# A change to a kernel

A Trainium2 kernel in Tile for eight cores. Each change is traced through the code before it is run; then its result is given, and at the end why.

## The inputs

From the reference program:

~~~python
kernel_name = 'mk_xattn_ffn_d1_seqx_r4_f7578e'
~~~

The reference program's inputs, by name, type and shape, before any split over the cores:

~~~text
x: bfloat16 [4, 512, 512]
ctx_2048: bfloat16 [4, 512, 512]
L0_ffn_Wg: bfloat16 [512, 4]
L0_ffn_bg: bfloat16 [4]
L0_ffn_W1: bfloat16 [4, 512, 2048]
L0_ffn_W2: bfloat16 [4, 2048, 512]
~~~

## The kernel

This version passes the check below. Lines that stand in the diff are not repeated here, as marked.

~~~python
import concourse.bass as bass
import concourse.tile as tile
from concourse import mybir
from concourse.libnrt import PhysicalAddress, get_dma_mask_from_physical, logical_to_physical_core_id
F32 = mybir.dt.float32
BF = mybir.dt.bfloat16
ALU = mybir.AluOpType
ACT = mybir.ActivationFunctionType
AX = mybir.AxisListType
GROUPS = [list(range(8))]
def input_shard_spec():
    rows = (("core_a", "core_b"), "hbm", None)
    return {
        "x": rows,
        "ctx_2048": rows,
        "L0_ffn_W1": (("core_a", "core_b"), None, None),
        "L0_ffn_W2": (("core_a", "core_b"), None, None),
    }
N_ENG = 8
def root_of(arm):
    first = arm.logical - arm.logical % 8
    phys = logical_to_physical_core_id(first, arm.node_id_4)
    pa = PhysicalAddress.from_phys(phys)
    mask, left = 0, get_dma_mask_from_physical(arm.pa.phys, phys)
    for e in reversed(range(16)):
        if (left >> e) & 1 and mask.bit_count() < N_ENG:
            mask |= 1 << e
    return pa, mask
def kernel(tc, ins, outs):
    nc = tc.nc
    x, ctx = ins["x"], ins["ctx_2048"]
    wg, bg, w1, w2 = ins["L0_ffn_Wg"], ins["L0_ffn_bg"], ins["L0_ffn_W1"], ins["L0_ffn_W2"]
    out = outs[0]
    V, S, G, T = nc.vector, nc.scalar, nc.gpsimd, nc.tensor
    pid = V.partition_id()
    pid_all = nc.partition_id()
    with tc.sbuf_pool(name="const", bufs=1) as cp, \
# ... lines 38 to 128 stand in the diff
                        hs = slice(64 * h, 64 * h + 64)
# ... lines 130 to 326 stand in the diff
                                           op0=ALU.mult, op1=ALU.add)
                    cand = wp.tile([128, 1], F32, name="cand")
                    V.scalar_tensor_tensor(out=cand[:], in0=cnt[:], scalar=step, in1=pre[:], op0=ALU.mult, op1=ALU.add)
                lo = wp.tile([128, 1], F32, name="lo")
                V.scalar_tensor_tensor(out=lo[:], in0=cnt[:], scalar=step, in1=lom[:], op0=ALU.mult, op1=ALU.add)
            xe = cp.tile([128, 17, 2], BF, name="xe")
            V.memset(xe[:, 16, :], 0.0)
            V.tensor_scalar(out=xe[:, 0:16, 0], in0=stk[:], scalar1=-2 * H, scalar2=lo[:], op0=ALU.add, op1=ALU.is_ge)
            V.scalar_tensor_tensor(out=xe[:, 0:16, 1], in0=stk[:], scalar=lo[:], in1=xe[:, 0:16, 0],
                                   op0=ALU.is_ge, op1=ALU.subtract)
            pp = ps.tile([128, 17, 2], F32, name="pp", tag="sm")
            T.matmul(pp[:], lhsT=tri[:], rhs=xe[:], start=True, stop=False)
# ... lines 339 to 345 stand in the diff
            V.scalar_tensor_tensor(out=u1[:], in0=pp[:, 0:16, 0], scalar=-1000.0, in1=xe[:, 0:16, 0], op0=ALU.add, op1=ALU.mult)
            u2 = wp.tile([128, 16], F32, name="u2")
            V.scalar_tensor_tensor(out=u2[:], in0=pp[:, 0:16, 1], scalar=ngt[:], in1=xe[:, 0:16, 1], op0=ALU.add, op1=ALU.mult)
            mine = cp.tile([128, 16], F32, name="mine")
            V.scalar_tensor_tensor(out=mine[:], in0=u1[:], scalar=744.0, in1=u2[:], op0=ALU.add, op1=ALU.add)
            slb = cp.tile([128, 16], BF, name="slb")
            V.tensor_scalar(out=slb[:], in0=mine[:], scalar1=256.0, scalar2=None, op0=ALU.min)
            n3 = cc.remote_dma_broadcast_einops(slall[:], slb[:], remote_sem=cc.sems[2], repeat="R p f -> S p R f")
            cc.wait_inc(cc.sems[2], n3, acquire=[slall[:]])
        oh = cp.tile([128, 16, 256], BF, name="oh")
        for c in range(16):
            V.tensor_scalar(out=oh[:, c, :], in0=iotaH[:], scalar1=mine[:, c:c + 1], scalar2=None, op0=ALU.is_equal)
        xs = cp.tile([128, 4, 256], BF, name="xs")
        dp = [pb.tile([128, 2, 512], F32, name=f"dp{i}", tag="big") for i in range(2)]
        for c in range(16):
            for d in range(4):
                T.matmul(dp[d // 2][:, d % 2, 0:256], lhsT=xall[:, c // 2, c % 2, 128 * d:128 * d + 128], rhs=oh[:, c, :],
                         start=(c == 0), stop=(c == 15))
        V.tensor_copy(out=xs[:, 0:2, :], in_=dp[0][:, :, 0:256])
        S.copy(out=xs[:, 2:4, :], in_=dp[1][:, :, 0:256])
        slo = wp.tile([128, 4, 2], BF, name="slo")
        V.tensor_copy(out=slo[:], in_=slall[:].rearrange("p (e h) c -> p e h c", h=2)[:, :, 0, bass.ds(pid * 2, 2)])
        pbf = wp.tile([128, 4, 2], BF, name="pbf")
        V.tensor_scalar(out=pbf[:], in0=s8s[:].rearrange("p t e -> p e t"), scalar1=-8.0, scalar2=None, op0=ALU.add)
        srow = cp.tile([128, 4, 256], BF, name="srow")
        prow = cp.tile([128, 4, 256], BF, name="prow")
        for src, dst in ((slo, srow), (pbf, prow)):
            bp = pb.tile([128, 2, 512], F32, name="bp", tag="big")
            bv = bp[:].rearrange("p a (b c) -> p (a b) c", b=2)
            for e in range(4):
                for t in range(2):
                    T.matmul(bv[:, e, 128 * t:128 * t + 128], lhsT=src[:, e, t:t + 1].broadcast_to([128, 128]), rhs=idb[:],
                             start=True, stop=True)
            V.tensor_copy(out=dst[:], in_=bv)
        comb = cp.tile([128, 16, 256], BF, name="comb")
        for c in range(16):
            e, k = c // 4, c % 4
            V.scalar_tensor_tensor(out=comb[:, c, :], in0=srow[:, e, :], scalar=iotap[:, k:k + 1], in1=prow[:, e, :],
                                   op0=ALU.is_equal, op1=ALU.mult)
        hT = cp.tile([128, 16, 256], BF, name="hT")
        for g in range(8):
            hp = ps.tile([128, 2, 256], F32, name="hp", tag="sm")
            for i in range(2):
                ht = 128 * (2 * g + i)
                for k in range(4):
                    T.matmul(hp[:, i, :], lhsT=w1s[:, k, ht:ht + 128], rhs=xs[:, k, :], start=(k == 0), stop=(k == 3))
            S.activation(out=hT[:, 2 * g:2 * g + 2, :], in_=hp[:], func=ACT.Gelu)
        ov2 = out[:, :, :].flatten().rearrange("(r t p d) -> p r t d", r=8, t=2, p=128)
        yh = [cp.tile([128, 2, 256], BF, name=f"y{h}") for h in range(2)]
        yall = [cp.tile([128, 8, 2, 256], BF, name=f"yall{h}") for h in range(2)]
        fo = [cp.tile([128, 256], BF, name=f"fo{i}") for i in range(4)]
        oall = [cp.tile([128, 8, 256], BF, name=f"oall{i}") for i in range(4)]
        with tc.collective(replica_groups=GROUPS, sems=6,
                           shared_outs=[yall[0][:], yall[1][:]] + [o[:] for o in oall]) as cc:
            for h in range(2):
                yp = ps.tile([128, 2, 256], F32, name="yp", tag="sm")
                for s in range(2):
                    for k in range(16):
                        T.matmul(yp[:, s, :], lhsT=hT[:, k, 128 * s:128 * s + 128],
                                 rhs=w2s[:, k, 256 * h:256 * h + 256], start=(k == 0), stop=(k == 15))
                V.tensor_copy(out=yh[h][:], in_=yp[:])
                n = cc.remote_dma_broadcast_einops(yall[h][:], yh[h][:], remote_sem=cc.sems[h], repeat="R p t f -> S p R t f")
                cc.wait_inc(cc.sems[h], n, acquire=[yall[h][:]])
            for h in range(2):
                for t in range(2):
                    op = ps.tile([128, 256], F32, name="op", tag="sm")
                    for c in range(16):
                        T.matmul(op[:], lhsT=comb[:, c, 128 * t:128 * t + 128], rhs=yall[h][:, c // 2, c % 2, :],
                                 start=(c == 0), stop=(c == 15))
                    V.tensor_tensor(out=fo[2 * h + t][:], in0=op[:], in1=x1[:, t, 256 * h:256 * h + 256], op=ALU.add)
# ... lines 416 to 429 stand in the diff
~~~

## The check

Each version is built for the chip and then run in the instruction-level simulator with its race detector on. The run must end, and the outputs must be finite and agree with the reference within bounds. A version can fail by a data race, a semaphore race, a deadlock, NaN or inf, wrong values, a read of memory that it has not written, or a refusal by the build. The simulator fills memory that was never written with NaN and refuses most reads of bytes that still belong to an earlier tile. Tile gives a tile its slot at its first write; tiles of one tag take their slots in the order in which the code first writes them, while other ready work may be reordered; a deadlock over slots is found when the kernel is built.

## Change 1, to the kernel above

~~~diff
--- before.py
+++ after.py
@@ -38,91 +38,174 @@
          tc.sbuf_pool(name="work", bufs=2) as wp, \
          tc.psum_pool(name="pb", bufs=3) as pb, \
          tc.psum_pool(name="ps", bufs=2) as ps:
-        xt = [cp.tile([128, 512], BF, name=f"xt{t}") for t in range(2)]
-        ct = [cp.tile([128, 512], BF, name=f"ct{t}") for t in range(2)]
-        for t in range(2):
-            nc.sync.dma_start(out=xt[t][:], in_=x[0, 128 * t:128 * t + 128, :])
-            nc.sync.dma_start(out=ct[t][:], in_=ctx[0, 128 * t:128 * t + 128, :])
-        diff = cp.tile([128, 128], F32, name="diff")
-        G.iota(diff[:], pattern=[[1, 128]], base=0, channel_multiplier=-1, allow_small_or_imprecise_dtypes=True)
-        eps = cp.tile([128, 1], F32, name="eps")
-        V.memset(eps[:], 1e-5)
-        lb = cp.tile([128, 1], F32, name="lb")
-        V.memset(lb[:], 0.34657359027997264 * 30)
-        l5 = cp.tile([128, 1], F32, name="l5")
-        V.memset(l5[:], 0.34657359027997264 * 30 + 1.6094379124341003)
-        tiny = cp.tile([128, 1], F32, name="tiny")
-        V.memset(tiny[:], 1e-30)
-        bd64 = cp.tile([128, 128], BF, name="bd64")
-        V.memset(bd64[:], 0.0)
-        for g in range(2):
-            V.memset(bd64[64 * g:64 * g + 64, 64 * g:64 * g + 64], 1.0)
-        zero = cp.tile([128, 512], BF, name="zero")
-        V.memset(zero[:], 0.0)
-        S.preload_act_table_set("natural_log_exp_and_others")
-        idb = cp.tile([128, 128], BF, name="idb")
-        V.tensor_scalar(out=idb[:], in0=diff[:], scalar1=0.0, scalar2=None, op0=ALU.is_equal)
-        def warm(tile, n):
-            for _ in range(n):
-                T.matmul(tile[:, 0, :], lhsT=zero[:, 0:128], rhs=zero[:], start=True, stop=True)
-        kn = [cp.tile([128, 512], BF, name=f"kn{t}") for t in range(2)]
-        qn = [cp.tile([128, 512], BF, name=f"qn{t}") for t in range(2)]
-        vT = cp.tile([128, 4, 4, 65], BF, name="vT")
-        G.memset(vT[:, :, :, 64:65], 1.0)
-        xT = cp.tile([128, 4, 256], BF, name="xT")
-        def unit(src, sq, dst, bias, floor):
-            ss = ps.tile([128, 512], F32, name="ss", tag="sm")
-            T.matmul(ss[:], lhsT=bd64[:], rhs=sq[:], start=True, stop=True)
-            ln = wp.tile([128, 512], F32, name="ln")
-            S.activation(out=ln[:], in_=ss[:], func=ACT.Ln, scale=float(2.0 ** 30), bias=tiny[:])
-            rn = wp.tile([128, 512], F32, name="rn")
-            S.activation(out=rn[:], in_=ln[:], func=ACT.Exp, scale=-0.5, bias=bias[:])
-            V.scalar_tensor_tensor(out=dst[:], in0=rn[:], scalar=floor, in1=src[:], op0=ALU.min, op1=ALU.mult)
-        def trans(src, t, first):
-            tp = ps.tile([128, 4, 128], BF, name="tp", tag="sm")
+        ET = mybir.EngineType
+        with tc.manual_schedule(engines={ET.PE, ET.Activation, ET.DVE, ET.Pool}):
+            xt = [cp.tile([128, 512], BF, name=f"xt{t}") for t in range(2)]
+            ct = [cp.tile([128, 512], BF, name=f"ct{t}") for t in range(2)]
+            for t in range(2):
+                nc.sync.dma_start(out=xt[t][:], in_=x[0, 128 * t:128 * t + 128, :])
+                nc.sync.dma_start(out=ct[t][:], in_=ctx[0, 128 * t:128 * t + 128, :])
+            wgb = cp.tile([128, 4, 4], BF, name="wgb")
+            nc.sync.dma_start(out=wgb[:], in_=wg.rearrange("(k p) e -> p k e", p=128))
+            bgb = cp.tile([128, 4], BF, name="bgb")
+            nc.sync.dma_start(out=bgb[:], in_=bg[None, :].broadcast_to([128, 4]))
+            w1s = cp.tile([128, 4, 2048], BF, name="w1s")
+            w2s = cp.tile([128, 16, 512], BF, name="w2s")
             for k in range(4):
-                T.transpose(tp[:, k, :], src[:, 128 * k:128 * k + 128], idb[:])
-            if first:
+                nc.sync.dma_start(out=w1s[:, k, :], in_=w1[0, 128 * k:128 * (k + 1), :])
+            for k in range(4):
+                nc.sync.dma_start(
+                    out=w2s[:, 4 * k:4 * k + 4, :],
+                    in_=w2[0, 512 * k:512 * (k + 1), :].rearrange("(k p) d -> p k d", p=128))
+            S.preload_act_table_set("natural_log_exp_and_others")
+            zero = cp.tile([128, 512], BF, name="zero")
+            V.memset(zero[:], 0.0)
+            eps = cp.tile([128, 1], F32, name="eps")
+            V.memset(eps[:], 1e-5)
+            tiny = cp.tile([128, 1], F32, name="tiny")
+            V.memset(tiny[:], 1e-30)
+            bd64 = cp.tile([128, 128], BF, name="bd64")
+            V.memset(bd64[:], 0.0)
+            for g in range(2):
+                V.memset(bd64[64 * g:64 * g + 64, 64 * g:64 * g + 64], 1.0)
+            lb = cp.tile([128, 1], F32, name="lb")
+            V.memset(lb[:], 0.34657359027997264 * 30)
+            l5 = cp.tile([128, 1], F32, name="l5")
+            V.memset(l5[:], 0.34657359027997264 * 30 + 1.6094379124341003)
+            c64 = cp.tile([128, 128], BF, name="c64")
+            V.memset(c64[:], 1.0 / 64)
+            oneb = cp.tile([128, 128], BF, name="oneb")
+            V.memset(oneb[:], 1.0)
+            diff = cp.tile([128, 128], F32, name="diff")
+            G.iota(diff[:], pattern=[[1, 128]], base=0, channel_multiplier=-1, allow_small_or_imprecise_dtypes=True)
+            idb = cp.tile([128, 128], BF, name="idb")
+            G.tensor_scalar(out=idb[:], in0=diff[:], scalar1=0.0, scalar2=None, op0=ALU.is_equal)
+            vT = cp.tile([128, 4, 4, 65], BF, name="vT")
+            G.memset(vT[:, :, :, 64:65], 1.0)
+            idf = cp.tile([128, 128], F32, name="idf")
+            G.tensor_scalar(out=idf[:], in0=diff[:], scalar1=0.0, scalar2=None, op0=ALU.is_equal)
+            iota = cp.tile([128, 512], BF, name="iota")
+            G.iota(iota[:], pattern=[[1, 512]], base=-256, channel_multiplier=0, allow_small_or_imprecise_dtypes=True)
+            cidx = cp.tile([128, 1], F32, name="cidx")
+            G.iota(cidx[:], pattern=[[0, 1]], base=0, channel_multiplier=1, allow_small_or_imprecise_dtypes=True)
+            iotap = cp.tile([128, 4], F32, name="iotap")
+            G.iota(iotap[:], pattern=[[128, 4]], base=-256, channel_multiplier=1, allow_small_or_imprecise_dtypes=True)
+            tri = cp.tile([128, 128], BF, name="tri")
+            G.tensor_scalar(out=tri[:], in0=diff[:], scalar1=0.5, scalar2=None, op0=ALU.is_gt)
+            h3 = cp.tile([128, 2, 4, 4], BF, name="h3")
+            ntri = cp.tile([128, 4, 4], F32, name="ntri")
+            sel4 = cp.tile([32, 2, 4], F32, name="sel4")
+            selb = cp.tile([32, 2, 4], F32, name="selb")
+            iotan = cp.tile([128, 128], BF, name="iotan")
+            def pool_consts():
+                G.memset(h3[:], 0.0)
+                G.memset(ntri[:], 0.0)
+                for i in range(1, 4):
+                    G.memset(ntri[:, i, 0:i], -1e-30)
+                G.iota(sel4[:], pattern=[[-16, 2], [-4, 4]], base=0, channel_multiplier=1, allow_small_or_imprecise_dtypes=True)
+                G.tensor_scalar(out=selb[:], in0=sel4[:], scalar1=-0.5, scalar2=None, op0=ALU.is_gt)
+                G.tensor_scalar(out=sel4[:], in0=sel4[:], scalar1=3.5, scalar2=None, op0=ALU.is_lt)
+                G.tensor_tensor(out=selb[:], in0=selb[:], in1=sel4[:], op=ALU.mult)
+                G.tensor_scalar(out=iotan[:], in0=iota[:, 256:384], scalar1=1.0 / 128, scalar2=None, op0=ALU.mult)
+            def tile_of(shape, dt, name):
+                return cp.tile(shape, dt, name=name)
+            kn = [tile_of([128, 512], BF, f"kn{t}") for t in range(2)]
+            qn = [tile_of([128, 512], BF, f"qn{t}") for t in range(2)]
+            xT = tile_of([128, 4, 256], BF, "xT")
+            st1 = [tile_of([128, 6], F32, f"st1{t}") for t in range(2)]
+            mv1 = [tile_of([128, 2], F32, f"mv1{t}") for t in range(2)]
+            rs1 = [tile_of([128, 1], F32, f"rs1{t}") for t in range(2)]
+            sqk = [tile_of([128, 512], BF, f"sqk{t}") for t in range(2)]
+            sqq = [tile_of([128, 512], BF, f"sqq{t}") for t in range(2)]
+            q0 = [tile_of([128, 512], F32, f"q0{t}") for t in range(2)]
+            lns = [tile_of([128, 512], F32, f"ln{i}") for i in range(2)]
+            rk = [tile_of([128, 512], F32, f"rk{t}") for t in range(2)]
+            rq = [tile_of([128, 512], F32, f"rq{t}") for t in range(2)]
+            negm = tile_of([128, 2, 4, 2], BF, "negm")
+            att = [tile_of([128, 2, 128], F32, f"att{u}") for u in range(4)]
+            x1 = tile_of([128, 2, 512], F32, "x1")
+            xn = tile_of([128, 2, 512], BF, "xn")
+            lg = tile_of([128, 2, 4], F32, "lg")
+            st2 = tile_of([128, 2, 2, 6], F32, "st2")
+            mv2 = tile_of([128, 2, 2], F32, "mv2")
+            rs2 = tile_of([128, 2], F32, "rs2")
+            mk = tile_of([128, 2], BF, "mk")
+            lpx = tile_of([128, 2, 4], F32, "lpx")
+            lx = [tile_of([128, 4], F32, f"lx{t}") for t in range(2)]
+            iotaH = tile_of([128, 256], BF, "iotaH")
+            sel = tile_of([32, 2], BF, "sel")
+            wgc = tile_of([128, 4, 4], F32, "wgc")
+            wg3 = tile_of([128, 4, 3, 4], BF, "wg3")
+            wgr = tile_of([128, 4, 4], F32, "wgr")
+            cm = tile_of([128, 2, 4, 128], BF, "cm")
+            wbar = tile_of([128, 1, 4], F32, "wbar")
+            bgf = tile_of([128, 4], F32, "bgf")
+            s8s = tile_of([128, 2, 4], F32, "s8s")
+            pay = tile_of([32, 128], BF, "pay")
+            cpay = tile_of([128, 4], BF, "cpay")
+            lom0 = tile_of([128, 1], F32, "lom0")
+            def warm(tile, n, on):
+                m = on.shape[-1]
+                for _ in range(n):
+                    T.matmul(tile[0:m, 0, :], lhsT=on, rhs=zero[:], start=True, stop=True)
+            def pse(shape, name, dt=F32):
+                return ps.tile(shape, dt, name=name, tag="sm")
+            def big(shape, name):
+                return pb.tile(shape, F32, name=name, tag="big")
+            def bn(t):
+                V.bn_stats(out=st1[t][:], in_=xt[t][:])
+                V.bn_aggr(out=mv1[t][:], in_=st1[t][:])
+            def rstd(t):
+                S.activation(out=rs1[t][:], in_=mv1[t][:, 1:2], func=ACT.Ln, bias=eps[:])
+                S.activation(out=rs1[t][:], in_=rs1[t][:], func=ACT.Exp, scale=-0.5)
+            def sums(sq, name):
+                ss = pse([128, 512], name)
+                T.matmul(ss[:], lhsT=bd64[:], rhs=sq[:], start=True, stop=True)
+                return ss
+            def ln_of(i, ss):
+                S.activation(out=lns[i][:], in_=ss[:], func=ACT.Ln, scale=float(2.0 ** 30), bias=tiny[:])
+            def exp_of(i, dst, bias):
+                S.activation(out=dst[:], in_=lns[i][:], func=ACT.Exp, scale=-0.5, bias=bias[:])
+            def center(E, t):
+                E.tensor_scalar(out=q0[t][:], in0=xt[t][:], scalar1=mv1[t][:, 0:1], scalar2=rs1[t][:], op0=ALU.subtract, op1=ALU.mult)
+            def kfin(t):
+                V.scalar_tensor_tensor(out=kn[t][:], in0=rk[t][:], scalar=1e12, in1=ct[t][:], op0=ALU.min, op1=ALU.mult)
+            def qfin(t):
+                V.scalar_tensor_tensor(out=qn[t][:], in0=rq[t][:], scalar=5e12, in1=q0[t][:], op0=ALU.min, op1=ALU.mult)
+            def trans(src, name):
+                tp = pse([128, 4, 128], name, BF)
+                for k in range(4):
+                    T.transpose(tp[:, k, :], src[:, 128 * k:128 * k + 128], idb[:])
+                return tp
+            def v_evac(t, tp):
                 V.tensor_copy(out=vT[:, :, 2 * t:2 * t + 2, 0:64], in_=tp[:].rearrange("p k (h d) -> p k h d", h=2))
-            else:
-                V.tensor_copy(out=xT[:, :, 128 * t:128 * t + 128], in_=tp[:])
-        def prologue(t):
-            sqk = wp.tile([128, 512], BF, name="sqk")
-            V.tensor_tensor(out=sqk[:], in0=ct[t][:], in1=ct[t][:], op=ALU.mult)
-            st1 = wp.tile([128, 6], F32, name="st1")
-            mv1 = wp.tile([128, 2], F32, name="mv1")
-            V.bn_stats(out=st1[:], in_=xt[t][:])
-            V.bn_aggr(out=mv1[:], in_=st1[:])
-            rs1 = wp.tile([128, 1], F32, name="rs1")
-            S.activation(out=rs1[:], in_=mv1[:, 1:2], func=ACT.Ln, bias=eps[:])
-            S.activation(out=rs1[:], in_=rs1[:], func=ACT.Exp, scale=-0.5)
-            q0 = wp.tile([128, 512], F32, name="q0")
-            V.tensor_scalar(out=q0[:], in0=xt[t][:], scalar1=mv1[:, 0:1], scalar2=rs1[:], op0=ALU.subtract, op1=ALU.mult)
-            unit(ct[t], sqk, kn[t], lb, 1e12)
-            sqq = wp.tile([128, 512], BF, name="sqq")
-            S.activation(out=sqq[:], in_=q0[:], func=ACT.Square)
-            unit(q0, sqq, qn[t], l5, 5e12)
-        negm = cp.tile([128, 2, 4, 2], BF, name="negm")
-        x1T = cp.tile([128, 4, 256], F32, name="x1T")
-        x1 = cp.tile([128, 2, 512], F32, name="x1")
-        xn = cp.tile([128, 2, 512], BF, name="xn")
-        lg = cp.tile([128, 2, 4], F32, name="lg")
-        st2 = cp.tile([128, 2, 2, 6], F32, name="st2")
-        mv2 = cp.tile([128, 2, 2], F32, name="mv2")
-        rs2 = cp.tile([128, 2], F32, name="rs2")
-        smt = {}
-        def scores(u):
-            t, qh = u // 2, u % 2
-            for qj in (2 * qh, 2 * qh + 1):
-                sp = pb.tile([128, 2, 512], F32, name="sp", tag="big")
+            def scores(u, i):
+                t, qj = u // 2, 2 * (u % 2) + i
+                sp = big([128, 2, 512], "sp")
                 for h in range(2):
                     hs = slice(64 * h, 64 * h + 64)
                     T.matmul(sp[:, h, :], lhsT=qn[t][hs, 128 * qj:128 * qj + 128], rhs=kn[t][hs, :], start=True, stop=True)
+                return sp
+            def smax(u, i, sp):
+                t, qj = u // 2, 2 * (u % 2) + i
                 V.tensor_reduce(out=negm[:, t, qj, :], in_=sp[:], axis=AX.X, op=ALU.max, negate=True)
-        def weights(u):
-            t, qh = u // 2, u % 2
-            for kp in range(2):
-                sp = pb.tile([128, 2, 2, 256], F32, name="st", tag="big")
+            def maxrow(u, E):
+                t, qh = u // 2, u % 2
+                mp = pse([128, 256], "mp")
+                for h in range(2):
+                    hs = slice(64 * h, 64 * h + 64)
+                    for j in range(2):
+                        T.matmul(mp[hs, 128 * j:128 * j + 128], lhsT=negm[:, t, 2 * qh + j, h:h + 1].broadcast_to([128, 64]),
+                                 rhs=idb[:], start=True, stop=True)
+                mt = wp.tile([128, 256], BF, name="mt")
+                if E is S:
+                    S.copy(out=mt[:], in_=mp[:])
+                else:
+                    V.tensor_copy(out=mt[:], in_=mp[:])
+                return mt
+            def weights(u, kp, mt):
+                t, qh = u // 2, u % 2
+                sp = big([128, 2, 2, 256], "st")
                 for k in range(2):
                     kk = 128 * (2 * kp + k)
                     for h in range(2):
@@ -130,197 +213,285 @@
                         T.matmul(sp[:, h, k, :], lhsT=kn[t][hs, kk:kk + 128], rhs=qn[t][hs, 256 * qh:256 * qh + 256],
                                  start=True, stop=False)
                     for h in range(2):
-                        for j in range(2):
-                            T.matmul(sp[:, h, k, 128 * j:128 * j + 128],
-                                     lhsT=negm[:, t, 2 * qh + j, h:h + 1].broadcast_to([128, 128]), rhs=idb[:],
-                                     start=False, stop=(j == 1))
+                        hs = slice(64 * h, 64 * h + 64)
+                        T.matmul(sp[:, h, k, :], lhsT=c64[hs, :], rhs=mt[hs, :], start=False, stop=True)
+                return sp
+            def expo(sp):
                 sm = wp.tile([128, 2, 2, 256], BF, name="smT", bufs=4)
                 S.activation(out=sm[:], in_=sp[:], func=ACT.Exp)
-                smt[u, kp] = sm
-        def values(u):
-            t, qh = u // 2, u % 2
-            ov = ps.tile([128, 2, 2, 65], F32, name="ov", tag="sm")
-            for h in range(2):
+                return sm
+            def values(u, half, sm, ov):
+                t = u // 2
+                for n in range(8):
+                    h, j, k = n // 4, n // 2 % 2, n % 2
+                    T.matmul(ov[:, j, h, :], lhsT=sm[:, h, k, 128 * j:128 * j + 128],
+                             rhs=vT[:, 2 * half + k, 2 * t + h, :], start=(half == 0 and n == 0), stop=(half == 1 and n == 7))
+            def atts(u, ov):
+                rd = wp.tile([128, 2, 2, 1], F32, name="rd")
+                V.reciprocal(out=rd[:], in_=ov[:, :, :, 64:65])
+                V.tensor_tensor(out=att[u][:].rearrange("p j (h d) -> p j h d", h=2), in0=ov[:, :, :, 0:64],
+                                in1=rd[:].broadcast_to([128, 2, 2, 64]), op=ALU.mult)
+            def rows(u):
+                t, qh = u // 2, u % 2
+                xp = pse([128, 256], "xp")
+                T.matmul(xp[:], lhsT=idb[:], rhs=xt[t][:, 256 * qh:256 * qh + 256], start=True, stop=False)
                 for j in range(2):
-                    for k in range(4):
-                        T.matmul(ov[:, j, h, :], lhsT=smt[u, k // 2][:, h, k % 2, 128 * j:128 * j + 128],
-                                 rhs=vT[:, k, 2 * t + h, :], start=(k == 0), stop=(k == 3))
-            rd = wp.tile([128, 2, 2, 1], F32, name="rd")
-            V.reciprocal(out=rd[:], in_=ov[:, :, :, 64:65])
-            at = wp.tile([128, 2, 2, 64], F32, name="at")
-            V.tensor_tensor(out=at[:], in0=ov[:, :, :, 0:64], in1=rd[:].broadcast_to([128, 2, 2, 64]), op=ALU.mult)
-            own = slice(128 * t, 128 * t + 128)
-            V.tensor_tensor(
-                out=x1T[:, 2 * qh:2 * qh + 2, own], in0=at[:].rearrange("p j h d -> p j (h d)"),
-                in1=xT[:, 2 * qh:2 * qh + 2, own], op=ALU.add)
-            xp = ps.tile([128, 256], F32, name="xp", tag="sm")
-            for j in range(2):
-                T.transpose(xp[:, 128 * j:128 * j + 128], x1T[:, 2 * qh + j, own], idf[:])
-            V.bn_stats(out=st2[:, t, qh, :], in_=xp[:])
-            S.copy(out=x1[:, t, 256 * qh:256 * qh + 256], in_=xp[:])
-        def norm2(t):
-            V.bn_aggr(out=mv2[:, t, :], in_=st2[:, t, :, :])
-            lp = ps.tile([128, 4], F32, name="lp", tag="sm")
-            for j in range(4):
-                T.matmul(lp[:], lhsT=x1T[:, j, 128 * t:128 * t + 128], rhs=wgc[:, j, :], start=(j == 0), stop=(j == 3))
-            S.activation(out=rs2[:, t:t + 1], in_=mv2[:, t, 1:2], func=ACT.Ln, bias=eps[:])
-            S.activation(out=rs2[:, t:t + 1], in_=rs2[:, t:t + 1], func=ACT.Exp, scale=-0.5)
-            lgt = lg[:, t, :]
-            V.scalar_tensor_tensor(out=lgt, in0=lp[:], scalar=rs2[:, t:t + 1], in1=bgf[:], op0=ALU.mult, op1=ALU.add)
-            nmx = wp.tile([128, 1], F32, name="nmx")
-            V.tensor_reduce(out=nmx[:], in_=lgt, axis=AX.X, op=ALU.max, negate=True)
-            em = wp.tile([128, 4], F32, name="em")
-            S.activation(out=em[:], in_=lgt, func=ACT.Exp, bias=nmx[:])
-            c1 = wp.tile([128, 4, 4], F32, name="c1")
-            V.tensor_tensor(out=c1[:], in0=lgt.unsqueeze(1).broadcast_to([128, 4, 4]),
-                            in1=lgt.unsqueeze(2).broadcast_to([128, 4, 4]), op=ALU.subtract)
-            V.tensor_tensor(out=c1[:], in0=c1[:], in1=ntri[:], op=ALU.is_gt)
-            rk = wp.tile([128, 4], F32, name="rk")
-            V.tensor_reduce(out=rk[:], in_=c1[:], axis=AX.X, op=ALU.add)
-            sm = wp.tile([128, 1], F32, name="sm")
-            V.scalar_tensor_tensor(out=em[:], in0=rk[:], scalar=1.5, in1=em[:], op0=ALU.is_lt, op1=ALU.mult, accum_out=sm[:])
-            V.reciprocal(out=sm[:], in_=sm[:])
-            s8 = s8s[:, t, :]
-            V.tensor_scalar(out=s8, in0=em[:], scalar1=sm[:], scalar2=8.0, op0=ALU.mult, op1=ALU.add)
-            hm = wp.tile([128, 2, 4], F32, name="hm")
-            V.tensor_scalar(out=hm[:, 0, :], in0=s8, scalar1=65528.0, scalar2=None, op0=ALU.add)
-            V.tensor_scalar(out=hm[:, 1, :], in0=s8, scalar1=504.0, scalar2=None, op0=ALU.add)
-            V.tensor_scalar(out=h3[:, t, :, 0], in0=hm[:, 0, :], scalar1=-65536.0, scalar2=None, op0=ALU.add)
-            V.scalar_tensor_tensor(out=h3[:, t, :, 1], in0=hm[:, 1, :], scalar=-512.0, in1=h3[:, t, :, 0],
-                                   op0=ALU.add, op1=ALU.subtract)
-            V.scalar_tensor_tensor(out=h3[:, t, :, 2], in0=s8, scalar=504.0, in1=hm[:, 1, :],
-                                   op0=ALU.add, op1=ALU.subtract)
-            hp = ps.tile([16, 128], BF, name="hp", tag="sm")
-            T.transpose(hp[:], h3[:, t].rearrange("p e k -> p (e k)"), idb[:])
-            V.tensor_copy(out=pay[:, 128 * t:128 * t + 128], in_=hp[:])
-        def normed(t):
-            V.tensor_scalar(out=xn[:, t, :], in0=x1[:, t, :], scalar1=mv2[:, t, 0:1],
-                            scalar2=rs2[:, t:t + 1], op0=ALU.subtract, op1=ALU.mult)
-        s8s = cp.tile([128, 2, 4], F32, name="s8s")
-        pay = cp.tile([16, 256], BF, name="pay")
-        jk = pb.tile([128, 2, 512], F32, name="jk", tag="big")
-        warm(jk, 6)
-        prologue(0)
-        warm(jk, 4)
-        wgb = cp.tile([128, 4, 4], BF, name="wgb")
-        nc.sync.dma_start(out=wgb[:], in_=wg.rearrange("(k p) e -> p k e", p=128))
-        bgb = cp.tile([128, 4], BF, name="bgb")
-        nc.sync.dma_start(out=bgb[:], in_=bg[None, :].broadcast_to([128, 4]))
-        w1s = cp.tile([128, 4, 2048], BF, name="w1s")
-        w2s = cp.tile([128, 16, 512], BF, name="w2s")
-        for k in range(4):
-            nc.sync.dma_start(out=w1s[:, k, :], in_=w1[0, 128 * k:128 * (k + 1), :])
-        for k in range(4):
-            nc.sync.dma_start(
-                out=w2s[:, 4 * k:4 * k + 4, :],
-                in_=w2[0, 512 * k:512 * (k + 1), :].rearrange("(k p) d -> p k d", p=128))
-        idf = cp.tile([128, 128], F32, name="idf")
-        G.tensor_scalar(out=idf[:], in0=diff[:], scalar1=0.0, scalar2=None, op0=ALU.is_equal)
-        tri = cp.tile([128, 128], BF, name="tri")
-        G.tensor_scalar(out=tri[:], in0=diff[:], scalar1=0.5, scalar2=None, op0=ALU.is_gt)
-        oneb = cp.tile([128, 128], BF, name="oneb")
-        G.memset(oneb[:], 1.0)
-        cidx = cp.tile([128, 1], F32, name="cidx")
-        G.iota(cidx[:], pattern=[[0, 1]], base=0, channel_multiplier=1, allow_small_or_imprecise_dtypes=True)
-        iota = cp.tile([128, 512], BF, name="iota")
-        G.iota(iota[:], pattern=[[1, 512]], base=-256, channel_multiplier=0, allow_small_or_imprecise_dtypes=True)
-        iotap = cp.tile([128, 4], F32, name="iotap")
-        G.iota(iotap[:], pattern=[[128, 4]], base=-256, channel_multiplier=1, allow_small_or_imprecise_dtypes=True)
-        ntri = cp.tile([128, 4, 4], F32, name="ntri")
-        G.memset(ntri[:], 0.0)
-        for i in range(1, 4):
-            G.memset(ntri[:, i, 0:i], -1e-30)
-        sel4 = cp.tile([16, 4], F32, name="sel4")
-        G.iota(sel4[:], pattern=[[-4, 4]], base=0, channel_multiplier=1, allow_small_or_imprecise_dtypes=True)
-        selb = cp.tile([16, 4], F32, name="selb")
-        G.tensor_scalar(out=selb[:], in0=sel4[:], scalar1=-0.5, scalar2=None, op0=ALU.is_gt)
-        G.tensor_scalar(out=sel4[:], in0=sel4[:], scalar1=3.5, scalar2=None, op0=ALU.is_lt)
-        G.tensor_tensor(out=selb[:], in0=selb[:], in1=sel4[:], op=ALU.mult)
-        h3 = cp.tile([128, 2, 4, 4], BF, name="h3")
-        G.memset(h3[:], 0.0)
-        iotaH = cp.tile([128, 256], BF, name="iotaH")
-        sel = cp.tile([16, 1], BF, name="sel")
-        wgc = cp.tile([128, 4, 4], F32, name="wgc")
-        wbar = cp.tile([128, 1, 4], F32, name="wbar")
-        bgf = cp.tile([128, 4], F32, name="bgf")
-        def late_consts():
-            V.tensor_copy(out=iotaH[:], in_=iota[:, bass.ds((pid % 2) * 256, 256)])
-            V.tensor_copy(out=sel[:], in_=selb[:, bass.ds(pid // 2, 1)])
-            wps = ps.tile([128, 4], F32, name="wps", tag="sm")
+                    T.matmul(xp[:, 128 * j:128 * j + 128], lhsT=att[u][:, j, :], rhs=idf[:], start=False, stop=(j == 1))
+                return xp
+            def bn2(u, xp):
+                V.bn_stats(out=st2[:, u // 2, u % 2, :], in_=xp[:])
+            def x1c(u, xp):
+                t, qh = u // 2, u % 2
+                S.copy(out=x1[:, t, 256 * qh:256 * qh + 256], in_=xp[:])
+            def rstd2(t):
+                S.activation(out=rs2[:, t:t + 1], in_=mv2[:, t, 1:2], func=ACT.Ln, bias=eps[:])
+                S.activation(out=rs2[:, t:t + 1], in_=rs2[:, t:t + 1], func=ACT.Exp, scale=-0.5)
+            def logits_x():
+                for t in range(2):
+                    lq = pse([128, 3, 4], "lq")
+                    for j in range(4):
+                        T.matmul(lq[:].rearrange("p k e -> p (k e)"), lhsT=xT[:, j, 128 * t:128 * t + 128],
+                                 rhs=wg3[:, j].rearrange("p k e -> p (k e)"), start=(j == 0), stop=(j == 3))
+                    V.tensor_reduce(out=lpx[:, t, :], in_=lq[:].rearrange("p k e -> p e k"), axis=AX.X, op=ALU.add)
+            def logits_a(t):
+                lp = pse([128, 4], "lp")
+                for j in range(4):
+                    T.matmul(lp[:], lhsT=att[2 * t + j // 2][:, j % 2, :], rhs=wgc[:, j, :], start=(j == 0), stop=(j == 3))
+                return lp
+            def logits_b(t):
+                V.scalar_tensor_tensor(out=lx[t][:], in0=lpx[:, t, :], scalar=rs2[:, t:t + 1], in1=bgf[:], op0=ALU.mult, op1=ALU.add)
+            def logits(t, lp):
+                V.scalar_tensor_tensor(out=lg[:, t, :], in0=lp[:], scalar=rs2[:, t:t + 1], in1=lx[t][:], op0=ALU.mult, op1=ALU.add)
+            def gate(t):
+                lgt = lg[:, t, :]
+                nmx = wp.tile([128, 1], F32, name="nmx")
+                V.tensor_reduce(out=nmx[:], in_=lgt, axis=AX.X, op=ALU.max, negate=True)
+                em = wp.tile([128, 4], F32, name="em")
+                S.activation(out=em[:], in_=lgt, func=ACT.Exp, bias=nmx[:])
+                c1 = wp.tile([128, 4, 4], F32, name="c1")
+                V.tensor_tensor(out=c1[:], in0=lgt.unsqueeze(1).broadcast_to([128, 4, 4]),
+                                in1=lgt.unsqueeze(2).broadcast_to([128, 4, 4]), op=ALU.subtract)
+                V.tensor_tensor(out=c1[:], in0=c1[:], in1=ntri[:], op=ALU.is_gt)
+                rk_ = wp.tile([128, 4], F32, name="rk_")
+                V.tensor_reduce(out=rk_[:], in_=c1[:], axis=AX.X, op=ALU.add)
+                sm = wp.tile([128, 1], F32, name="sm")
+                V.scalar_tensor_tensor(out=em[:], in0=rk_[:], scalar=1.5, in1=em[:], op0=ALU.is_lt, op1=ALU.mult, accum_out=sm[:])
+                V.reciprocal(out=sm[:], in_=sm[:])
+                s8 = s8s[:, t, :]
+                V.tensor_scalar(out=s8, in0=em[:], scalar1=sm[:], scalar2=8.0, op0=ALU.mult, op1=ALU.add)
+                hm = wp.tile([128, 2, 4], F32, name="hm")
+                V.tensor_scalar(out=hm[:, 0, :], in0=em[:], scalar1=sm[:], scalar2=65536.0, op0=ALU.mult, op1=ALU.add)
+                V.tensor_scalar(out=hm[:, 1, :], in0=em[:], scalar1=sm[:], scalar2=512.0, op0=ALU.mult, op1=ALU.add)
+                V.tensor_scalar(out=h3[:, t, :, 0], in0=hm[:, 0, :], scalar1=-65536.0, scalar2=None, op0=ALU.add)
+                V.scalar_tensor_tensor(out=h3[:, t, :, 1], in0=hm[:, 1, :], scalar=-512.0, in1=h3[:, t, :, 0],
+                                       op0=ALU.add, op1=ALU.subtract)
+                V.scalar_tensor_tensor(out=h3[:, t, :, 2], in0=s8, scalar=504.0, in1=hm[:, 1, :],
+                                       op0=ALU.add, op1=ALU.subtract)
+                sv = wp.tile([128, 4], F32, name="sv")
+                V.tensor_scalar(out=sv[:], in0=s8, scalar1=-8.0, scalar2=None, op0=ALU.add)
+                return sv
+            def cmask(t, sv, e):
+                V.tensor_scalar(out=cm[:, t, e, :], in0=iotan[:], scalar1=sv[:, e:e + 1], scalar2=None, op0=ALU.is_le)
+            def normed(t):
+                G.tensor_scalar(out=xn[:, t, :], in0=x1[:, t, :], scalar1=mv2[:, t, 0:1], scalar2=rs2[:, t:t + 1],
+                                op0=ALU.subtract, op1=ALU.mult)
+            jk = big([128, 2, 512], "jk")
+            V.memset(lom0[:], -(2.0 ** -7) - 2.0 ** -21)
+            warm(jk, 5, zero[:, 0:128])
+            S.activation(out=sqk[0][:], in_=ct[0][:], func=ACT.Square)
+            bn(0)
+            rstd(0)
+            bn(1)
+            center(V, 0)
+            V.tensor_tensor(out=sqq[0][:], in0=q0[0][:], in1=q0[0][:], op=ALU.mult)
+            ss = sums(sqk[0], "ssk0")
+            ln_of(0, ss)
+            exp_of(0, rk[0], lb)
+            rstd(1)
+            tp = trans(ct[0], "tpc0")
             for k in range(4):
-                T.matmul(wps[:], lhsT=oneb[:], rhs=wgb[:, k, :], start=(k == 0), stop=(k == 3))
-            V.tensor_scalar(out=wbar[:, 0, :], in0=wps[:], scalar1=1.0 / 512, scalar2=None, op0=ALU.mult)
+                T.matmul(jk[:, 1, 0:4], lhsT=oneb[:], rhs=wgb[:, k, :], start=(k == 0), stop=(k == 3))
+            warm(jk, 2, sqk[0][:, 0:128])
+            v_evac(0, tp)
+            ss = sums(sqq[0], "ssq0")
+            ln_of(1, ss)
+            exp_of(1, rq[0], l5)
+            kfin(0)
+            V.tensor_scalar(out=wbar[:, 0, :], in0=jk[:, 1, 0:4], scalar1=1.0 / 512, scalar2=None, op0=ALU.mult)
             V.tensor_tensor(out=wgc[:], in0=wgb[:], in1=wbar[:].broadcast_to([128, 4, 4]), op=ALU.subtract)
             V.tensor_copy(out=bgf[:], in_=bgb[:])
-        scores(0)
-        prologue(1)
-        trans(ct[0], 0, True)
-        scores(1)
-        late_consts()
-        weights(0)
-        scores(2)
-        trans(xt[0], 0, False)
-        values(0)
-        weights(1)
-        trans(ct[1], 1, True)
-        scores(3)
-        trans(xt[1], 1, False)
-        values(1)
-        weights(2)
-        norm2(0)
-        values(2)
-        weights(3)
-        values(3)
-        norm2(1)
-        for t in range(2):
-            normed(t)
+            tp = trans(ct[1], "tpc1")
+            warm(jk, 4, sqq[0][:, 0:128])
+            v_evac(1, tp)
+            S.activation(out=sqk[1][:], in_=ct[1][:], func=ACT.Square)
+            center(G, 1)
+            G.tensor_tensor(out=sqq[1][:], in0=q0[1][:], in1=q0[1][:], op=ALU.mult)
+            G.tensor_copy(out=wg3[:, :, 0, :], in_=wgc[:])
+            G.tensor_tensor(out=wgr[:], in0=wgc[:], in1=wg3[:, :, 0, :], op=ALU.subtract)
+            G.tensor_copy(out=wg3[:, :, 1, :], in_=wgr[:])
+            G.tensor_tensor(out=wg3[:, :, 2, :], in0=wgr[:], in1=wg3[:, :, 1, :], op=ALU.subtract)
+            pool_consts()
+            ss = sums(sqk[1], "ssk1")
+            ln_of(0, ss)
+            exp_of(0, rk[1], lb)
+            tp = trans(xt[0], "tpx0")
+            S.copy(out=xT[:, :, 0:128], in_=tp[:])
+            qfin(0)
+            sp = {}
+            for u, i in ((0, 0), (0, 1), (1, 0)):
+                sp[u, i] = scores(u, i)
+                smax(u, i, sp[u, i])
+            ss = sums(sqq[1], "ssq1")
+            ln_of(1, ss)
+            tp = trans(xt[1], "tpx1")
+            exp_of(1, rq[1], l5)
+            S.copy(out=xT[:, :, 128:256], in_=tp[:])
+            sp[1, 1] = scores(1, 1)
+            mt = maxrow(0, S)
+            logits_x()
+            smax(1, 1, sp[1, 1])
+            w = weights(0, 0, mt)
+            e00 = expo(w)
+            w2_ = weights(0, 1, mt)
+            kfin(1)
+            qfin(1)
+            mt1 = maxrow(1, S)
+            e01 = expo(w2_)
+            w = weights(1, 0, mt1)
+            e10 = expo(w)
+            sa = scores(2, 0)
+            smax(2, 0, sa)
+            w = weights(1, 1, mt1)
+            e11 = expo(w)
+            ov = pse([128, 2, 2, 65], "ov")
+            values(0, 0, e00, ov)
+            values(0, 1, e01, ov)
+            atts(0, ov)
+            sb = scores(2, 1)
+            smax(2, 1, sb)
+            sa = scores(3, 0)
+            ov = pse([128, 2, 2, 65], "ov")
+            values(1, 0, e10, ov)
+            values(1, 1, e11, ov)
+            atts(1, ov)
+            smax(3, 0, sa)
+            sb = scores(3, 1)
+            smax(3, 1, sb)
+            mt2 = maxrow(2, S)
+            xp0 = rows(0)
+            bn2(0, xp0)
+            w = weights(2, 0, mt2)
+            e20 = expo(w)
+            w = weights(2, 1, mt2)
+            e21 = expo(w)
+            mt3 = maxrow(3, V)
+            x1c(0, xp0)
+            xp1 = rows(1)
+            bn2(1, xp1)
+            V.bn_aggr(out=mv2[:, 0, :], in_=st2[:, 0, :, :])
+            x1c(1, xp1)
+            rstd2(0)
+            V.tensor_copy(out=iotaH[:], in_=iota[:, bass.ds((pid % 2) * 256, 256)])
+            V.tensor_copy(out=sel[:], in_=selb[:, :, bass.ds(pid // 2, 1)].rearrange("p t o -> p (t o)"))
+            w = weights(3, 0, mt3)
+            e30 = expo(w)
+            w = weights(3, 1, mt3)
+            e31 = expo(w)
+            lp = logits_a(0)
+            logits_b(0)
+            logits(0, lp)
+            normed(0)
+            ov = pse([128, 2, 2, 65], "ov")
+            values(2, 0, e20, ov)
+            values(2, 1, e21, ov)
+            atts(2, ov)
+            sv0 = gate(0)
+            ov = pse([128, 2, 2, 65], "ov")
+            values(3, 0, e30, ov)
+            xp2 = rows(2)
+            values(3, 1, e31, ov)
+            bn2(2, xp2)
+            atts(3, ov)
+            xp3 = rows(3)
+            bn2(3, xp3)
+            V.bn_aggr(out=mv2[:, 1, :], in_=st2[:, 1, :, :])
+            V.tensor_copy(out=mk[:], in_=mv2[:, 1, :])
+            rstd2(1)
+            jk2 = big([128, 2, 512], "jk2")
+            lp = logits_a(1)
+            warm(jk2, 6, mk[:])
+            logits_b(1)
+            logits(1, lp)
+            sv1 = gate(1)
+            x1c(2, xp2)
+            x1c(3, xp3)
+            normed(1)
+            hp = pse([32, 128], "hp", BF)
+            T.transpose(hp[:], h3[:].rearrange("p t e k -> p (t e k)"), idb[:])
+            for e in range(2):
+                cmask(0, sv0, e)
+                cmask(1, sv1, e)
+            V.tensor_copy(out=pay[:], in_=hp[:])
+            for e in range(2, 4):
+                cmask(0, sv0, e)
+                cmask(1, sv1, e)
+            cn = pse([128, 4], "cn")
+            for e in range(4):
+                for t in range(2):
+                    T.matmul(cn[:, e:e + 1], lhsT=cm[:, t, e, :], rhs=oneb[:, 0:1], start=(t == 0), stop=(t == 1))
+            V.tensor_copy(out=cpay[:], in_=cn[:])
+            warm(jk2, 4, h3[:].rearrange("p t e k -> p (t e k)"))
         H = 2.0 ** -21
-        rall = cp.tile([16, 8, 256], BF, name="rall")
+        rall = cp.tile([32, 8, 128], BF, name="rall")
         xall = cp.tile([128, 8, 2, 512], BF, name="xall")
         slall = cp.tile([128, 8, 16], BF, name="slall")
-        with tc.collective(replica_groups=GROUPS, shared_outs=[rall[:], xall[:], slall[:]], sems=3) as cc:
+        call = cp.tile([128, 8, 4], BF, name="call")
+        with tc.collective(replica_groups=GROUPS, shared_outs=[rall[:], xall[:], slall[:], call[:]], sems=4) as cc:
             n1 = cc.remote_dma_broadcast_einops(rall[:], pay[:], remote_sem=cc.sems[0], repeat="R p f -> S p R f")
+            n4 = cc.remote_dma_broadcast_einops(call[:], cpay[:], remote_sem=cc.sems[3], repeat="R p f -> S p R f")
             n2 = cc.remote_dma_broadcast_einops(xall[:], xn[:], remote_sem=cc.sems[1], repeat="R p t f -> S p R t f")
             cc.wait_inc(cc.sems[0], n1, acquire=[rall[:]])
+            cc.wait_inc(cc.sems[3], n4, acquire=[call[:]])
             cc.wait_inc(cc.sems[1], n2, acquire=[xall[:]])
-            jk = pb.tile([128, 2, 512], F32, name="jk2", tag="big")
-            warm(jk, 8)
+            warm(jk2, 3, h3[:].rearrange("p t e k -> p (t e k)"))
             rep = []
             for g in range(2):
                 rp = pb.tile([128, 2, 512], F32, name=f"rep{g}", tag="big")
                 for i in range(2):
-                    r = 4 * g + 2 * i
-                    T.matmul(rp[:, i, :], lhsT=sel[:].broadcast_to([16, 128]),
-                             rhs=rall[:, r:r + 2, :].rearrange("p r f -> p (r f)"), start=True, stop=True)
+                    T.matmul(rp[:, i, :], lhsT=sel[:, g:g + 1].broadcast_to([32, 128]),
+                             rhs=rall[:, 4 * i:4 * i + 4, :].rearrange("p r f -> p (r f)"), start=True, stop=True)
                 rep.append(rp)
             tk = ps.tile([128, 16], F32, name="tk", tag="sm")
-            for c in range(16):
-                T.matmul(tk[:, c:c + 1], lhsT=rall[:, c // 2, 128 * (c % 2):128 * (c % 2) + 128], rhs=sel[:], start=True, stop=True)
+            for r in range(8):
+                T.matmul(tk[:, 2 * r:2 * r + 2], lhsT=rall[:, r, :], rhs=sel[:], start=True, stop=True)
             stk = cp.tile([128, 16], F32, name="stk")
-            lo = wp.tile([128, 1], F32, name="lo")
-            V.memset(lo[:], -H)
-            cand = wp.tile([128, 1], F32, name="cand")
-            V.tensor_scalar(out=cand[:], in0=cidx[:], scalar1=2.0 ** -7, scalar2=-H, op0=ALU.mult, op1=ALU.add)
             bits = (7, 14, 20)
+            lo = None
             for r in range(3):
                 step = 2.0 ** -bits[r]
+                ind = wp.tile([128, 1], BF, name="ind")
                 cd = wp.tile([128, 1], F32, name="cd")
-                jd = wp.tile([128, 1024], BF, name="jd")
-                V.tensor_scalar(out=jd[:], in0=rep[0][:].rearrange("p a b -> p (a b)"), scalar1=cand[:], scalar2=None,
-                                op0=ALU.is_ge, op1=ALU.add, accum_out=cd[:])
-                ca = wp.tile([128, 1], F32, name="ca")
-                ja = wp.tile([128, 1024], BF, name="ja")
-                S.activation(out=ja[:], in_=rep[1][:].rearrange("p a b -> p (a b)"), func=ACT.Sign, scale=-1.0,
-                             bias=cand[:], accum_out=ca[:])
-                ind = wp.tile([128, 1], BF, name="ind")
-                V.tensor_scalar(out=ind[:], in0=cd[:], scalar1=2.0, scalar2=ca[:], op0=ALU.mult, op1=ALU.is_ge)
+                if r == 0:
+                    V.tensor_reduce(out=cd[:], in_=call[:, :, bass.ds(pid // 2, 1)].rearrange("p r o -> p o r"), axis=AX.X, op=ALU.add)
+                    V.tensor_scalar(out=ind[:], in0=cd[:], scalar1=511.5, scalar2=None, op0=ALU.is_ge)
+                else:
+                    jd = wp.tile([128, 1024], BF, name="jd")
+                    V.tensor_scalar(out=jd[:], in0=rep[0][:].rearrange("p a b -> p (a b)"), scalar1=cand[:], scalar2=None,
+                                    op0=ALU.is_ge, op1=ALU.add, accum_out=cd[:])
+                    ca = wp.tile([128, 1], F32, name="ca")
+                    ja = wp.tile([128, 1024], BF, name="ja")
+                    S.activation(out=ja[:], in_=rep[1][:].rearrange("p a b -> p (a b)"), func=ACT.Sign, scale=-1.0,
+                                 bias=cand[:], accum_out=ca[:])
+                    V.tensor_scalar(out=ind[:], in0=cd[:], scalar1=2.0, scalar2=ca[:], op0=ALU.mult, op1=ALU.is_ge)
                 cnt = ps.tile([128, 1], F32, name="cnt", tag="sm")
                 T.matmul(cnt[:], lhsT=oneb[:], rhs=ind[:], start=True, stop=True)
-                warm(jk, 4)
-                if r == 0:
+                if r:
+                    warm(jk2, 4 if r < 2 else 2, ind[:].broadcast_to([128, 128]))
+                else:
                     V.tensor_copy(out=stk[:], in_=tk[:])
-                lom = wp.tile([128, 1], F32, name="lom")
-                V.tensor_scalar(out=lom[:], in0=lo[:], scalar1=-step, scalar2=None, op0=ALU.add)
+                lom = lom0 if r == 0 else wp.tile([128, 1], F32, name="lom")
+                if r:
+                    V.tensor_scalar(out=lom[:], in0=lo[:], scalar1=-step, scalar2=None, op0=ALU.add)
                 if r < 2:
                     pre = wp.tile([128, 1], F32, name="pre")
                     V.scalar_tensor_tensor(out=pre[:], in0=cidx[:], scalar=2.0 ** -bits[r + 1], in1=lom[:],
@@ -339,7 +510,9 @@
             for c in range(16):
                 T.matmul(pp[:, c + 1:17, :], lhsT=oneb[:], rhs=xe[:, c:c + 1, :].broadcast_to([128, 16 - c, 2]),
                          start=False, stop=(c == 15))
-            warm(jk, 4)
+            warm(jk2, 4, xe[:].rearrange("p c k -> p (c k)"))
+            glu = wp.tile([128, 1], F32, name="glu")
+            S.activation(out=glu[:], in_=lo[:], func=ACT.Gelu)
             ngt = wp.tile([128, 1], F32, name="ngt")
             V.tensor_scalar(out=ngt[:], in0=pp[:, 16, 0:1], scalar1=-1000.0, scalar2=None, op0=ALU.add)
             u1 = wp.tile([128, 16], F32, name="u1")
@@ -416,14 +589,15 @@
             for arm in tc.SwitchCoreId([mybir.EngineType.Pool]):
                 rank = arm.logical % 8
                 pa, mask = root_of(arm)
-                for i in range(4):
+                for i in range(4 if rank else 0):
                     cc.remote_dma(oall[i][:, rank, :], fo[i][:], remote_sem=cc.sems[2 + i],
                                   pid=pa.pnc, routing_id=pa.rid, dma_engine_mask=mask)
                 if rank == 0:
                     for i in range(4):
-                        cc.wait_inc(cc.sems[2 + i], 8 * N_ENG, acquire=[oall[i][:]])
+                        cc.wait_inc(cc.sems[2 + i], 7 * N_ENG, acquire=[oall[i][:]])
         with tc.If(pid_all == 0):
             for i in range(4):
                 h, t = i // 2, i % 2
                 eng = nc.sync if i % 2 == 0 else nc.scalar
-                eng.dma_start(out=ov2[:, :, t, 256 * h:256 * h + 256], in_=oall[i][:])
+                eng.dma_start(out=ov2[:, 0, t, 256 * h:256 * h + 256], in_=fo[i][:])
+                eng.dma_start(out=ov2[:, 1:8, t, 256 * h:256 * h + 256], in_=oall[i][:, 1:8, :])
~~~

### Trace

1. Hunks in the diff's order.
 - `@@ -38` and `@@ -130`: the prologue, attention and gating move into `with tc.manual_schedule(engines={ET.PE, ET.Activation, ET.DVE, ET.Pool})`. Constants and DMAs are moved up. Most work tiles become single-use `cp` tiles. PSUM tiles come from `pse` (pool `ps`, tag "sm", `bufs=2`) and `big` (pool `pb`, tag "big", `bufs=3`). Row maxima go through `mt` and `c64`, `xp` is now built by matmuls, and `pay` becomes [32,128].
 - Same hunk, collective: `rall` becomes [32,8,128], `call` and `cpay` are new, `sems=4`. The first search round counts from `call`.
 - `@@ -339`: `warm(jk2, ...)` and a `glu` activation.
 - `@@ -416`: rank 0 no longer sends to itself. The wait becomes `7 * N_ENG`, and the output is written by two DMAs per tile.

2. New operands. `mt` is written by S or V before `weights` reads it. `c64` is filled with 1/64, and 64 rows of a repeated value sum to that value, so `c64[hs, :]` against `mt[hs, :]` adds the negated maximum to every row. In `maxrow`, the `mp[hs, ...]` outputs start at partitions 0 and 64. `iotan` reads `iota[:, 256:384]`, values 0 to 127, scaled by 1/128. GpSimd operands (`q0`, `xt`, `wgc`, `h3`, `xn`, `x1`) are all SBUF. `atts`, `logits` and `rows` give VectorE at most one PSUM tensor. No illegal operand shows here.

3. Written bits in `values`: only `half == 0 and n == 0` has `start=True`. The tile is 2*2*65 = 260 fp32, inside one bank. The Trainium skill's PSUM page says that `first_mm` clears the bits of the whole bank on the quadrants written and that a later matmul overwrites where a bit is clear. The other three column groups therefore start by overwriting on half 0 and accumulate on half 1. This closes.

4. The manual schedule needs a slot trace. The block names four engines, so each of their streams is taken in the order written. PSUM is 2 banks x 3 for `pb` plus 1 bank x 2 for `ps`, which is 8 banks. Question: does each first write of "sm" find a slot that earlier instructions on the other engines free?
 "sm" order, first trips: `ssk0`, `tpc0`, `ssq0`, `tpc1`, `ssk1`, `tpx0`.
 - `ssq0` needs `ssk0` free. `ln_of(0, ss)` on S follows the `sqk[0]` square and `rstd(0)`.
 - `tpc1` needs `tpc0` free, by `v_evac(0, tp)`.
 - `ssk1` needs `ssq0` free, by `ln_of(1, ss)`.
 - `tpx0` needs `tpc1` free, by `v_evac(1, tp)`.
 All of these are earlier in their streams.

5. Next: `ssq1`, `tpx1`, `mp0`, `lq0`, `lq1`, `mp1`. `ssq1` takes the slot of `ssk1` after `ln_of(0)`. `tpx1` takes that of `tpx0` after the S copy to `xT`. `mp0` follows `ln_of(1)`, `lq0` follows the second `xT` copy, `lq1` follows the copy to `mt`, and `mp1` follows V's first `lpx` reduce. V runs both reduces before `smax(1, 1, ...)`, and `mp1` needs that `smax`. No cycle.

6. "big" in the same stretch: `jk`, `sp00`, `sp01`, `sp10`, `sp11`, `st00`, `st01`, `st10`, `sa20`, `st11`, `sb21`, `sa30`, `sb31`. `sp10` takes the slot of `jk` after its last `warm` and the `wbar` read. Each later one takes a slot freed by an earlier `smax` or `expo`; for instance `sb31` follows `e11`. `smT` has four slots, and `e20` reuses that of `e00` after `values(0, 0, ...)`. This closes.

7. "sm" middle: `ov0`, `ov1`, `mp2`, `xp0`, `mp3`, `xp1`, `lp0`, `ov2`. `mp2` follows `atts(0, ov)` and `xp0` follows `atts(1, ov)`. `mp3` follows the S copy of `mt2`. `xp1` needs `xp0` or `mp3` free; for `xp0` that means `bn2(0, xp0)` and `x1c(0, xp0)`. S reaches `x1c(0, xp0)` after `e20` and `e21`, whose `weights` are earlier on PE. `lp0` follows V's copy of `mt3`. `ov2` follows `bn2(1, xp1)` and `x1c(1, xp1)`, and that copy stands before `rstd2(0)`, `e30` and `e31` on S. All close.

8. "sm" end: `ov3`, `xp2`, `xp3`, `lp1`. `ov3` takes the slot of `lp0` after `logits(0, lp)`. `xp2` takes that of `ov2` after `atts(2, ov)`. `xp3` takes that of `ov3` after `atts(3, ov)`; V reaches it after `gate(0)` and `bn2(2, xp2)`, both of which can run. Now both slots hold `xp2` and `xp3`.

9. Next on PE is `lp = logits_a(1)`, which opens `pse([128, 4], "lp")`, a third live "sm" tile. It needs `xp2` or `xp3` free. The readers of `xp2` are `bn2(2, xp2)` and `x1c(2, xp2)`; of `xp3`, `bn2(3, xp3)` and `x1c(3, xp3)`. The `bn2` calls are done on V. The `x1c` copies are `S.copy(out=x1[...], in_=xp[:])`, written after `sv1 = gate(1)`.

10. What stands before them on S? After `rstd2(1)` comes, inside `gate(1)`, `S.activation(out=em[:], in_=lgt, func=ACT.Exp, bias=nmx[:])`. It reads `lg[:, 1, :]`, written by `V.scalar_tensor_tensor(out=lg[:, t, :], in0=lp[:], ...)`, which reads the `lp` that PE has not been able to open. The loop is: PE `lp` waits for S `x1c(2)`, S `x1c(2)` stands behind S `em`, `em` waits for V `logits(1, lp)`, and that waits for PE `lp`.

11. Could something break the loop? A free scheduler could pull `x1c(2, xp2)` before `em`, since its only input, `xp2`, is ready. The block lists `ET.Activation`, and the code places `x1c(0, xp0)` before `rows(1)` by hand, so the written order is what it keeps. Could `lp` sit elsewhere? `pse` always uses `ps` with tag "sm", and the context line keeps `bufs=2`. `jk2` is in the other pool and gives no slot. The loop stands.

12. Remaining places. The gather: rank 0's own rows come from `fo[i]`, and `oall[i][:, 1:8, :]` are the seven remote rows, matching `7 * N_ENG`. The search: `call` counts candidates 2^-7 apart and compares with 511.5; `lom0` equals -2^-7 - 2^-21, that is `lo - step` with `lo = -H`. In the collective, `jk2` and the two `rep` tiles fill the three "big" slots, which fits. None of these fails earlier than step 10.

13. Weighing: the operands, bits and counts close. The three live "sm" tiles over two slots, with the freeing copies behind `gate(1)` on ScalarE, form a cycle on the written order. The one doubt is whether the manual block truly pins ScalarE's order. The forecast is a slot deadlock found at build.

Verdict before the run: it deadlocks (chance of passing: 7 in 100).

### Result

The version deadlocked.

~~~text
concourse.bass_interp.DeadlockException: Deadlock detected!
Tile lp_622 (needed by I-623, InstMatmult from kernel.py::259) is waiting for a slot of tag 'sm' of pool 'ps' (bufs=2); all of that tag's slots are held by xp_596, xp_612.
If the tiles on a line above must be live at the same time, raise bufs= for their tag or give some of them another tag.
Core 0, ins I-624, InstMatmult from kernel.py::259 deadlocked waiting for instruction I-623, InstMatmult from kernel.py::259 to start in instruction I-624
Core 0, ins I-625, InstMatmult from kernel.py::259 deadlocked waiting for instruction I-624, InstMatmult from kernel.py::259 to start in instruction I-625
Core 0, ins I-627, InstMatmult from kernel.py::150 deadlocked waiting for instruction I-626, InstMatmult from kernel.py::259 to start in instruction I-627
Core 0, ins I-628, InstMatmult from kernel.py::150 deadlocked waiting for instruction I-627, InstMatmult from kernel.py::150 to start in instruction I-628
Core 0, ins I-629, InstMatmult from kernel.py::150 deadlocked waiting for instruction I-628, InstMatmult from kernel.py::150 to start in instruction I-629
Core 0, ins I-634, InstTensorScalarPtr from kernel.py::264 deadlocked waiting for instruction I-626, InstMatmult from kernels/ti
~~~

## Trying a fix

Steps 9 and 10 already found this fault. In the message, `lp_622` is the tile opened by `logits_a(1)`, and holders `xp_596` and `xp_612` are `xp2` and `xp3`. A repair must place one `x1c` copy before `gate(1)` in ScalarE's order; `xp2` is the earlier filled.

~~~diff
--- before.py
+++ after.py
@@ -419,4 +419,5 @@
             rstd2(1)
             jk2 = big([128, 2, 512], "jk2")
+            x1c(2, xp2)
             lp = logits_a(1)
             warm(jk2, 6, mk[:])
@@ -424,5 +425,4 @@
             logits(1, lp)
             sv1 = gate(1)
-            x1c(2, xp2)
             x1c(3, xp3)
             normed(1)
~~~

The copy of `xp2` needs nothing that waits for `lp`, so ScalarE can run it after `rstd2(1)`, and `lp` gets that slot. `hp` then takes the slot of `lp` after `logits(1, lp)`, and `cn` can take that of `xp3` after `x1c(3, xp3)`. No tile or byte is added. The remaining risk is a fault past this point, in the count exchange, the search or the gather, which the deadlock hid; recounting those lines shows none. Chance of passing: 77 in 100.

The patched version passed the check.

The patched version passed, confirming that `lp` gets its slot; it was not run on a chip. The patch cures the cycle. The copy `x1c(3, xp3)` can stay after `gate(1)`, since nothing written ahead of it on ScalarE needs `hp` or `cn`. It gives up the written place of one copy after `gate(1)`. "A repair must place one `x1c` copy before `gate(1)`" is too strong: `lp` could also have come from `big`.

## Why change 1 failed

The deciding rule comes from the message (two slots, both held) together with `manual_schedule`, which lists `ET.Activation`: a ready copy cannot pass an activation written ahead of it. Before the change these lines stood under no manual schedule, and `values(u)` wrote its `S.copy` out of `xp` right after `bn_stats`, ahead of `norm2`, which opened `lp`.

On a chip. The build stops while the instructions are being ordered, so no program exists and nothing reaches a chip.

The trace in hindsight. The forecast was right, and by the true cause. Steps 8 to 10 decided it, and they hold.

Step 11 rested on a reading of `manual_schedule` as keeping the written order. The result settles that doubt, since moving one `x1c` call in the text removes the deadlock. Step 12's remarks on the gather and the search were not tested by the failing run, which never reached them; the patched version keeps those lines and passes.

To carry over. When a change pins engines to written order, list the live tiles of each tag at every new tile, and check that, for at least one tile that holds a slot, every last reader or writer stands ahead, on its own engine, of anything that needs the new tile, directly or through another engine, and does not itself wait for such a thing.
